# A change to a kernel

A Trainium2 kernel in raw Bass. Each change is traced through the code before it is run; then its result is given, and at the end why.

## The inputs

From the reference program:

~~~python
kernel_name = 'mk_gnn_preln_d4_gnn_r8_1b7988'
~~~

The reference program's inputs, by name, type and shape:

~~~text
x: float32 [6250, 128]
src: int32 [106250]
dst: int32 [106250]
edge_attr_128: float32 [106250, 128]
L0_gnn_W: float32 [128, 128]
L0_gnn_a: float32 [256]
L1_gnn_W1_w: float32 [128, 128]
L1_gnn_W1_b: float32 [128]
L1_gnn_W2_w: float32 [128, 128]
L1_gnn_W2_b: float32 [128]
L1_gnn_Watt_w: float32 [128, 128]
L1_gnn_Watt_b: float32 [128]
L1_gnn_a: float32 [256, 1]
L2_gnn_W_pre: float32 [128, 128]
L2_gnn_b_pre: float32 [128]
L2_gnn_W_conv: float32 [3, 128, 128]
L2_gnn_b_conv: float32 [3, 128]
L2_gnn_W_upd: float32 [3, 256, 128]
L2_gnn_b_upd: float32 [3, 128]
L3_gnn_W_f: float32 [384, 128]
L3_gnn_b_f: float32 [128]
L3_gnn_W_s: float32 [384, 128]
L3_gnn_b_s: float32 [128]
~~~

## The kernel

This version passes the check below. Parts that the changes do not touch are left out, as marked.

~~~python
from contextlib import ExitStack
import concourse.bass as bass
from concourse import mybir
F32 = mybir.dt.float32
BF16 = mybir.dt.bfloat16
I32 = mybir.dt.int32
ALU = mybir.AluOpType
ACT = mybir.ActivationFunctionType
AX = mybir.AxisListType
RMAX = bass.bass_isa.ReduceOp.max
P = 128
N = 6250
# ... lines 13 to 22 left out
U = 4
RING = 4
ARING = 10
TURNS = 2
TILES = 880
# ... lines 28 to 39 left out
TILES0 = 960
# ... lines 41 to 46 left out
NEAR = (0, 1, -1)
# ... lines 48 to 50 left out
WINDOWS = 25 + len(NEAR)
# ... lines 52 to 61 left out
SLAB = NB * 131 + 36
# ... lines 63 to 65 left out
def steps(eng, count, ring, lag, step, load=None, head=None):
# ... lines 67 to 98 left out
def gnn(nc, io, out):
    with ExitStack() as ctx:
# ... lines 101 to 115 left out
        slab_ab = sb("slab_ab", [P, 2 * SLAB])
        slab_a, slab_b = slab_ab[:, 0:SLAB], slab_ab[:, SLAB:2 * SLAB]
# ... lines 118 to 127 left out
        lane_bf = sb("lane_bf", [P, P], BF16)
        ones = sb("ones", [P, P])
        stats = sb("stats", [P, 4, NB])
        by_src = {"idx": slab_a[:, 0:TILES0].bitcast(I32), "lo": slab_a[:, TILES0:2 * TILES0],
                  "same": slab_a[:, 5000:5000 + TILES0], "words": slab_a[0:1, 6000:6000 + BATCHES0].bitcast(I32),
                  "count": BATCHES0}
# ... lines 134 to 140 left out
        by_dst = {"count": BATCHES, "idx": sb("dst_idx", [P, TILES], I32), "lo": sb("dst_lo", [P, TILES]),
# ... lines 142 to 159 left out
        for name, width in (("l0", W_ATT), ("l1", W_ATT), ("l1w2", D), ("pre", D), ("td", 2 * D),
                            ("u0", D), ("u1", D), ("u2", D)):
# ... lines 162 to 168 stand in the diff
                    pool.memset(tri[:], 1.0).then_inc(made, 1)
                    pool.iota(lane[:], pattern=[[1, P]], base=0, channel_multiplier=0,
                              allow_small_or_imprecise_dtypes=True).then_inc(made, 1)
                    pool.iota(lane_bf[:], pattern=[[1, P]], base=0, channel_multiplier=0,
# ... lines 173 to 176 left out
                    pool.affine_select(out=ident[:], in_=ident[:], compare_op=ALU.not_equal, fill=1.0, base=0,
# ... lines 178 to 187 left out
        def sort_views(home):
            work = slab_b
            col = lambda n: work[:, n * COLS:(n + 1) * COLS]
            return {"record": home[:, 0:COLS * REC].rearrange("p (c w) -> p c w", w=REC),
                    "slot": home[:, COLS * REC:COLS * (REC + 1)].bitcast(I32),
                    "key": col(0).bitcast(I32), "nbr": col(1).bitcast(I32), "blk": col(2), "mask": col(3),
# ... lines 194 to 196 left out
        base = sb("base", [P, 64])
# ... lines 198 to 207 left out
        dst_signs = slab_a[:, 4200:4264]
        lane_fours, lane_base = slab_a[:, 4264:4328], slab_a[:, 4328:4392]
        finds = slab_a[:, 4400:4900]
# ... lines 211 to 219 left out
        def send_groups(pool, placed, passed, chunks):
            for c in chunks:
                if placed is not None:
                    pool.wait_ge(placed, c + 1)
                    hold_wait(pool, passed)
                for j in range(c * 2 * CHUNK0, min(GROUPS, (c + 1) * 2 * CHUNK0)):
                    pool.indirect_dma_start(
                        out=grouped, out_offset=bass.IndirectOffsetOnAxis(ap=slot0[:, j:j + 1], axis=0),
# ... lines 228 to 230 left out
        def sort_sources(chunks):
            v = sort_views(slab_a)
# ... lines 233 to 241 left out
            def small(n):
                at[0] += n
                return slab_a[:, at[0] - n:at[0]]
# ... lines 245 to 251 left out
            tile_no, after = small(TILES0), small(TILES0)
            tb = rings[:, 2048:2048 + TILES0]
            tbi = rings[0:1, 3100:3100 + TILES0].bitcast(I32)
            HALF = 25
            loaded, ready, chain, cleared = (sem(f"s0_{n}") for n in ("loaded", "ready", "chain", "cleared"))
# ... lines 257 to 263 stand in the diff
                @block.sync
# ... lines 265 to 307 left out
                def _(dve):
                    count = [0]
                    def link(ins):
                        count[0] += 1
                        ins.then_inc(chain, 1)
                        dve.wait_ge(chain, count[0])
# ... lines 314 to 396 left out
                    for c in range(CHUNKS0):
# ... lines 398 to 405 left out
                        dve.tensor_tensor(slot0[:, js], slot_f[:, 0:n], group_no[:, js], ALU.add).then_inc(placed, 1)
                        dve.wait_ge(placed, c + 1)
# ... lines 408 to 423 left out
                def _(pe):
# ... lines 425 to 433 left out
                    pe.matmul(bas[:, 0:BLKS], number[0:BLKS, 1:2].to_broadcast([BLKS, P]),
# ... lines 435 to 439 left out
                    pe.matmul(til[:, 1, 0:TILES0 - 512], pk, after[0:BLKS, 512:TILES0], start=True, stop=True
                              ).then_inc(summed, 1)
                @block.gpsimd
                def _(pool):
# ... lines 444 to 449 left out
                    pool.iota(tile_no[:, :], pattern=[[1, TILES0]], base=0, channel_multiplier=0,
# ... lines 451 to 453 left out
                    pool.affine_select(out=pick[:], in_=pick[:], compare_op=ALU.not_equal, fill=0.0, base=0,
                                       pattern=[[0, P]], channel_multiplier=1).then_inc(picked, 1)
                    pool.wait_ge(picked, 1)
                    pool.affine_select(out=pick[:], in_=pick[:], compare_op=ALU.not_equal, fill=0.0, base=-BLKS,
                                       pattern=[[0, P]], channel_multiplier=1).then_inc(picked, 1)
                    pool.wait_ge(cleared, 16)
                    send_groups(pool, placed, passed, chunks)
        def place_edges(tag, key_in, nbr_in, home, order, with_loops, pool_program=None):
            v = sort_views(home)
            loaded, ready, chain = sem(f"{tag}_loaded"), sem(f"{tag}_ready"), sem(f"{tag}_chain")
            counted, placed, summed = sem(f"{tag}_counted"), sem(f"{tag}_placed"), sem(f"{tag}_summed")
# ... lines 465 to 468 left out
            past_end, tile_no = slab_h[:, 0:CHUNKS * P], slab_h[:, 1024:1024 + CHUNKS * P]
# ... lines 470 to 476 stand in the diff
                rno = local.enter_context(nc.psum_tensor(f"{tag}_rno", [P, 2, 512], F32))
# ... lines 478 to 494 left out
                def _(dve):
                    def body(dve):
                        count = [0]
                        def link(ins):
                            count[0] += 1
                            ins.then_inc(chain, 1)
                            dve.wait_ge(chain, count[0])
                        rec = v["record"]
                        def find_windows():
# ... lines 504 to 543 left out
                                link(dve.tensor_scalar(win_idx[0:BLKS, 25 + n:26 + n], high[0:BLKS, :], float(PER_TILE),
                                                       None, ALU.add))
                            link(dve.tensor_copy(win_idx[0:BLKS, 0:25], bas[0:BLKS, 320:345]))
                            link(dve.tensor_copy(win_idx[64:64 + BLKS, 0:24], bas[64:64 + BLKS, 320:344]))
                            dve.wait_ge(summed, 8)
                            link(dve.scalar_tensor_tensor(in_order[:, :], tot[:, 5:6], 0.0, fits[:, :],
                                                          ALU.is_equal, ALU.mult))
                        def low_numbers():
                            link(dve.tensor_single_scalar(v["int2"], v["key"], P - 1, ALU.bitwise_and))
                            link(dve.tensor_scalar(v["scan"], v["blk"], float(BLKS), -1000.0, ALU.is_equal, ALU.mult))
# ... lines 554 to 578 left out
                        def count_step(s, r):
                            if past(s, 2):
                                dve.wait_ge(masked, s - 1)
                            dve.tensor_scalar(v[("mask", "pos")[r]], v["blk"], lane[:, bass.ds(s, 1)], 0.0,
                                              ALU.is_equal, ALU.add, accum_out=cnt[:, bass.ds(s, 1)]).then_inc(masked, 1)
# ... lines 584 to 631 left out
                        dve.tensor_scalar(v["mask"][0:BUCKETS, 0:TILES - COLS], tile_no[0:BUCKETS, COLS:TILES],
                                          start[0:BUCKETS, 1:2], None, ALU.is_ge).then_inc(counted, 1)
# ... lines 634 to 647 left out
                        link(dve.tensor_copy(order["words"][:, :], quad[:, :, 0]))
                        for k in range(1, U):
                            link(dve.tensor_single_scalar(quad[:, :, k], quad[:, :, k], 8 * k, ALU.logical_shift_left))
                            link(dve.tensor_tensor(order["words"][:, :], order["words"][:, :], quad[:, :, k],
# ... lines 652 to 655 left out
                        def place_pair(i):
                            done = i * 6 + counts
                            pair = [(i * 2 + u, v[("mask", "mask2")[u]], v[("scan", "scan2")[u]]) for u in range(2)]
                            for u, (b, mask, scan) in enumerate(pair):
                                if past(i, 1):
                                    dve.wait_ge(masked, done - 1 + u)
                                dve.tensor_scalar(mask, v["blk"], lane[:, bass.ds(b, 1)], None, ALU.is_equal
                                                  ).then_inc(masked, 1)
                            for u, (b, mask, scan) in enumerate(pair):
                                dve.wait_ge(masked, done + 1 + u)
                                dve.tensor_tensor_scan(scan, mask, mask, base[:, bass.ds(b, 1)],
                                                       ALU.add, ALU.max).then_inc(masked, 1)
                            for u, (b, mask, scan) in enumerate(pair):
                                dve.wait_ge(masked, done + 3 + 2 * u)
                                hold_wait(dve, passed)
                                dve.copy_predicated(v["pos"], mask.bitcast(I32), scan).then_inc(masked, 1)
# ... lines 672 to 683 left out
                        with dve.If(is_in_order(dve) == 0):
                            low_numbers()
                            link(dve.tensor_tensor(v["mask"], v["key"], v["nbr"], ALU.is_equal))
                            link(dve.scalar_tensor_tensor(rec[:, :, 2], v["mask"], -1000.0, rec[:, :, 1],
                                                          ALU.mult, ALU.add))
                            dve.wait_ge(placed, 1)
                            link(dve.tensor_scalar(rec[:, :, 3], v["int"], float(E - 1), None, ALU.min))
                            place()
                    if with_loops:
                        body(dve)
                    else:
                        unordered(dve, body)
                @block.tensor
                def _(pe):
                    def body(pe):
# ... lines 699 to 709 left out
                        if with_loops:
# ... lines 711 to 714 left out
                            weight_of = bucket[0:BUCKETS, 6:7].to_broadcast([BUCKETS, P])
# ... lines 716 to 720 left out
                        pe.matmul(bas[:, 0:BUCKETS], start[0:BUCKETS, 2:3].to_broadcast([BUCKETS, P]),
# ... lines 722 to 727 left out
                        pe.matmul(til[:, 1, COLS - 512:TILES - 512], pk, v["mask"][0:BUCKETS, 0:TILES - COLS],
                                  start=True, stop=True).then_inc(summed, 1)
                        if with_loops:
                            pe.wait_ge(counted, 6)
                            pe.matmul(bas[:, 128:128 + BUCKETS], bucket[0:BUCKETS, 2:3].to_broadcast([BUCKETS, P]),
# ... lines 733 to 750 left out
                def _(pool):
                    def body(pool):
# ... lines 753 to 756 left out
                        if with_loops:
                            pool.iota(win_base[:, 0:25], pattern=[[2 * P, 25]], base=0, channel_multiplier=0,
                                      allow_small_or_imprecise_dtypes=True).then_inc(numbered, 1)
                            pool.iota(v["int"], pattern=[[1, COLS]], base=0, channel_multiplier=COLS).then_inc(placed, 1)
                        else:
                            pool.memset(pick[:], 1.0).then_inc(placed, 1)
                            pool.wait_ge(placed, 1)
# ... lines 764 to 776 left out
        def scatter(pool, tag, home, table, first=0, count=COLS // SU):
# ... lines 778 to 782 left out
            def step(s, r):
                if within(s, count):
# ... lines 785 to 787 left out
                    pool.tensor_copy(scatter_rec[:, r, :],
                                     record[:, bass.ds(s * (SU * REC) + first * SU * REC, SU * REC)])
                    pool.tensor_copy(scatter_slot[:, r, :], v["slot"][:, bass.ds(s * SU + first * SU, SU)]
                                     ).then_inc(staged, 1)
                if past(s, 1):
# ... lines 793 to 795 left out
                    for k in range(SU):
                        pool.indirect_dma_start(
                            out=target,
                            out_offset=bass.IndirectOffsetOnAxis(ap=scatter_slot[:, before, k:k + 1], axis=0),
                            in_=scatter_rec[:, before, k * REC:(k + 1) * REC], in_offset=None
                        ).then_inc(sent[before], 16)
            steps(pool, count, SR, 1, step)
            for r in range(SR):
                pool.wait_ge(sent[r], 16 * SU * (count // SR))
# ... lines 805 to 813 left out
        def is_in_order(eng):
            return nc.values_load_multi_w_load_instructions(
# ... lines 816 to 822 stand in the diff
                        scatter(pool, "ss", slab_acc, sorted_src)
                        scatter(pool, "sd", slab_a, sorted_dst)
        def load_destinations(pool_program):
            rowed, widened, turned, named = (sem(f"ld_{n}") for n in ("rowed", "widened", "turned", "named"))
            row_ints = slab_h[:, 0:CHUNKS * 2 * P].bitcast(I32)
            row_floats = slab_h[:, CHUNKS * 2 * P:CHUNKS * 4 * P]
# ... lines 829 to 835 stand in the diff
                    with pool.If(is_in_order(pool) == 1):
                        for c in range(CHUNKS):
                            pool.indirect_dma_start(
                                out=row_ints[:, c * 2 * P:(c + 1) * 2 * P], out_offset=None, in_=pairs,
                                in_offset=bass.IndirectOffsetOnAxis(ap=row_idx[:, c:c + 1], axis=0)
# ... lines 841 to 852 left out
                def _(dve):
                    with dve.If(is_in_order(dve) == 1):
# ... lines 855 to 859 left out
                        dve.scalar_tensor_tensor(by_dst["lo"][:, :], tile_block, -float(P), ends[0][:, 0:TILES],
# ... lines 861 to 864 left out
                        dve.scalar_tensor_tensor(by_dst["noloop"][:, :], loop, -1000.0, by_dst["lo"][:, :],
                                                 ALU.mult, ALU.add)
        def load_orders():
            got, widened, turned, named = (sem(f"ls_{n}") for n in ("got", "widened", "turned", "named"))
            raw = slab_b[:, 0:TILES * REC]
            words = raw.rearrange("p (t w) -> p t w", w=REC)
# ... lines 871 to 877 stand in the diff
                    with sp.If(is_in_order(sp) == 1):
                        sp.dma_start(packed.rearrange("p (c w) -> p c w", w=P),
                                     grouped[0:packs * P * PER_TILE, :].rearrange("(c p g) w -> p c (g w)", p=P, g=PER_TILE)
                                     ).then_inc(got, 16)
                    with sp.Else():
                        sp.dma_start(raw, sorted_src[:, 0:TILES * REC]).then_inc(got, 16)
                        sp.wait_ge(named, 1)
                        sp.dma_start(raw, sorted_dst[:, 0:TILES * REC]).then_inc(got, 16)
# ... lines 886 to 893 left out
                def _(dve):
                    with dve.If(is_in_order(dve) == 1):
                        dve.wait_ge(got, 16)
# ... lines 897 to 900 left out
                        dve.tensor_copy(whole, own_end[:, 0:TILES0]).then_inc(named, 1)
# ... lines 902 to 905 left out
                        dve.tensor_copy(by_src["lo"], low)
                    with dve.Else():
                        dve.memset(by_src["idx"][:, TILES:TILES0], 0)
                        dve.memset(by_src["lo"][:, TILES:TILES0], -1.0)
                        dve.memset(by_src["same"][:, TILES:TILES0], 1.0)
                        dve.memset(by_src["words"][:, BATCHES:BATCHES0], (BLKS - 1) * 0x01010101)
                        dve.wait_ge(got, 16)
                        dve.tensor_copy(by_src["idx"][:, 0:TILES], words[:, :, 0])
                        dve.tensor_copy(by_src["lo"][:, 0:TILES], words[:, :, 1]).then_inc(named, 1)
                        dve.wait_ge(got, 32)
                        dve.tensor_copy(by_dst["idx"][:, :], words[:, :, 0])
                        dve.tensor_copy(by_dst["lo"][:, :], words[:, :, 1])
                        dve.tensor_copy(by_dst["noloop"][:, :], words[:, :, 2])
                        dve.tensor_copy(by_dst["edge"][:, :], words[:, :, 3])
        def load_weights(pool_program=None):
            got, multiplied = sem("w_got"), sem("w_multiplied")
# ... lines 922 to 924 left out
            cols = slab_b[:, 260:264]
# ... lines 926 to 932 stand in the diff
                         (weights["l0"][:, 0:D], io["w0_t"]), (weights["l1"][:, 0:D], io["w1"]),
                         (weights["l1w2"][:, :], io["w2"]), (weights["pre"][:, :], io["wpre"]),
                         (cols[:, 0:1], io["batt"]), (cols[:, 1:4], io["bconv_t"])]
                for n in range(3):
                    loads += [(wct[:, n, :], io["wconv_t"][n]), (top[:, n, :], io["wupd"][n, 0:D, :]),
                              (weights[f"own{n}"][:, :], io["wupd"][n, D:2 * D, :]),
                              (biases[f"u{n}"][:, :], io["bupd"][n:n + 1, :].to_broadcast([P, D]))]
# ... lines 940 to 942 left out
                loads += [(biases["l1"][:, 0:D], io["b1"].to_broadcast([P, D])),
                          (biases["l1w2"][:, :], io["b2"].to_broadcast([P, D])),
                          (biases["pre"][:, :], io["bpre"].to_broadcast([P, D])),
                          (biases["td"][:, 0:D], io["bf"].to_broadcast([P, D])),
                          (biases["td"][:, D:2 * D], io["bs"].to_broadcast([P, D]))]
                @block.sync
                def _(sp):
                    for dst, src in loads:
                        sp.dma_start(dst, src).then_inc(got, 16)
                @block.tensor
                def _(pe):
                    pe.wait_ge(got, 16 * len(loads))
                    pe.matmul(ps[0][:, 0:2], w0, a01[:, 0:2], start=True, stop=True)
                    pe.matmul(ps[1][:, 0:2], w1t, a01[:, 2:4], start=True, stop=True)
                    pe.matmul(ps[1][:, 2:4], cols[:, 0:1].to_broadcast([P, P]), a01[:, 2:4], start=True, stop=True)
                    for n in range(3):
                        pe.matmul(ps[2 + n][:, 0:D], wct[:, n, :], top[:, n, :], start=True, stop=True)
                        last = pe.matmul(ps[2 + n][:, D:2 * D], cols[:, 1 + n:2 + n].to_broadcast([P, P]),
# ... lines 961 to 978 left out
        def norm(tag, pool_program=None):
            chain, rooted = sem(f"{tag}_chain"), sem(f"{tag}_rooted")
            sq = blocks(slab_b)
            mean, var, std, inv = (stats[:, i, :] for i in range(4))
# ... lines 983 to 989 stand in the diff
                    count = [0]
                    def link(ins):
                        count[0] += 1
                        ins.then_inc(chain, 1)
                        dve.wait_ge(chain, count[0])
# ... lines 995 to 1012 left out
        def dense(tag, sources, mats, bias, width, target=None, target2=None, table=None, relu=False,
# ... lines 1014 to 1020 left out
            tsb = [rows[:, 1024 + r * 512:1024 + r * 512 + ns * DB * D].rearrange("p (i f) -> p i f", f=P)
# ... lines 1022 to 1028 stand in the diff
                @block.scalar
                def _(act):
                    def body(act):
                        def step(s, r):
                            if within(s, DBATCHES):
                                if past(s, 2):
                                    act.wait_ge(turned, s - 1)
                                for i, src in enumerate(sources):
                                    last = act.activation(stage[r][:, i, :, :], src[:, bass.ds(s * DB, DB), :], ACT.Copy)
# ... lines 1038 to 1098 left out
                if table is not None:
                    trows = table.rearrange("(b p) f -> p b f", p=P)
                    @block.sync
                    def _(sp):
                        def body(sp):
                            def step(q, r):
                                sp.wait_ge(evacuated, q + 1)
                                src = oring[r] if target is None else target[:, bass.ds(q * DB, DB), :]
                                sp.dma_start(trows[:, bass.ds(q * DB, DB), :], src).then_inc(stored[r], 16)
# ... lines 1108 to 1111 left out
        def gathers(pool, tag, sources, freed, ring=RING):
            staged, passed = sem(f"{tag}_staged"), sem(f"{tag}_passed")
            def step(s, r):
                if within(s, BATCHES):
                    if past(s, ring):
                        for table, idx, stage, place, got in sources:
                            pool.wait_ge(got[r], (s // ring if isinstance(s, int) else (s - r) // ring) * (16 * U))
# ... lines 1119 to 1121 left out
                if past(s, 1):
# ... lines 1123 to 1127 left out
                    for k in range(U):
                        for table, idx, stage, place, got in sources:
# ... lines 1130 to 1132 left out
                            ).then_inc(got[before], 16)
            steps(pool, BATCHES, ring, 1, step, head=2)
        def feed(pool, tag, table, order, place, got, freed, ring=ARING):
            idx = order["idx"]
            staged, passed = sem(f"{tag}_staged"), sem(f"{tag}_passed")
            def fetch(half, turn):
                pool.tensor_copy(stage_idx[:, half * ARING:(half + 1) * ARING, :].rearrange("p r k -> p (r k)"),
                                 idx[:, bass.ds(turn * (ARING * U), ARING * U)]).then_inc(staged, 1)
            def turns(first, opening, closing):
                for half in range(TURNS):
                    turn = first + half
                    pool.wait_ge(staged, turn + 1)
                    for r in range(ARING):
# ... lines 1146 to 1151 left out
                        for k in range(U):
# ... lines 1153 to 1156 left out
                            ).then_inc(got[slot], 16)
# ... lines 1158 to 1163 left out
        def arrived(eng, got, s, r, per):
            ring = len(got)
            eng.wait_ge(got[r], (s // ring + 1) * per if isinstance(s, int) else (s - r) // ring * per + per)
        class Windows:
            def __init__(self):
                self.got, self.chain, self.ready, self.turned, self.taken = (
                    sem(f"wn_{n}") for n in ("got", "chain", "ready", "turned", "taken"))
# ... lines 1171 to 1173 left out
            def load(self, pool):
                rows_of = grouped
                for c in range(WINDOWS):
                    pool.indirect_dma_start(
                        out=self.raw[:, c * P:(c + 1) * P], out_offset=None, in_=rows_of,
                        in_offset=bass.IndirectOffsetOnAxis(ap=win_idx[:, c:c + 1], axis=0)).then_inc(self.got, 16)
            def groups(self, c, n):
                return [g for g in range(GRPS) if c <= 2 * g < min(c + n, 25)]
            def on_vector(self, dve, banks):
                count = [0]
                taken = [0]
                def link(ins):
                    count[0] += 1
                    ins.then_inc(self.chain, 1)
                    dve.wait_ge(self.chain, count[0])
# ... lines 1189 to 1192 left out
                with dve.If(is_in_order(dve) == 1):
                    link(dve.memset(late_bf[:, (GRPS - 1) * 2 * LATE:], -1.0))
                    dve.wait_ge(self.got, 16 * WINDOWS)
                    for n, (c, width) in enumerate(self.pieces):
# ... lines 1197 to 1209 left out
                        link(dve.tensor_tensor(columns(dst), columns(dst), win_base[:, c:c + width].unsqueeze(2)
                                               .to_broadcast([P, width, P]), ALU.subtract))
# ... lines 1212 to 1220 left out
                    for n, near in enumerate(NEAR):
                        dve.wait_ge(self.turned, GRPS + n + 1)
                        first = max(0, -near)
                        for h in range(2):
# ... lines 1225 to 1227 left out
                            dve.tensor_copy(near_numbers(slice(1, GRPS - 1))[:, :, n, 4 * h:4 * h + SPAN],
                                            turned[:, SPAN + near:BLKS - 1 + near].rearrange("p (g j) -> p g j", j=SPAN))
                            last = dve.tensor_copy(near_numbers(GRPS - 1)[:, n, 4 * h:4 * h + 1],
                                                   turned[:, BLKS - 1 + near:BLKS + near])
                        last.then_inc(self.taken, 1)
            def on_tensor(self, pe, banks):
                with pe.If(is_in_order(pe) == 1):
                    count = 0
                    for n, (c, width) in enumerate(self.pieces):
                        pe.wait_ge(self.ready, n + 1)
# ... lines 1238 to 1261 left out
        def attention(tag, table, order, own, sums, floor_at_zero, maxima=None, prelude=None):
            mask_ready, scored, leaky = sem(f"{tag}_mask"), sem(f"{tag}_scored"), sem(f"{tag}_leaky")
# ... lines 1264 to 1273 left out
            mask = [tiles4(work(U * P // 2).bitcast(BF16)) for _ in range(2)]
# ... lines 1275 to 1279 left out
            drop = [work(U) for _ in range(2)]
# ... lines 1281 to 1290 stand in the diff
                got = [sem(f"{tag}_got{r}") for r in range(ARING)]
                @block.gpsimd
                def _(pool):
                    feed(pool, tag, table, order, ring, got, mixed)
                @block.vector
# ... lines 1296 to 1301 stand in the diff
                    dve.memset(run[4], 0.0).then_inc(cleared, 1)
                    dve.wait_ge(cleared, 1)
                    load = BlockWords(nc, dve, order["words"], 4)
                    def step(s, rr, word):
# ... lines 1306 to 1315 stand in the diff
                            if not past(s, 4):
                                return
                            q = s - 4
                            acc = sums[:, bass.ds(block_of[k], 1), :].rearrange("p b f -> p (b f)")
                            dve.wait_ge(merged, q * U + k)
                            if maxima is not None:
                                dve.tensor_copy(maxima[:, bass.ds(block_of[k], 1)],
# ... lines 1323 to 1325 left out
                        if not (past(s, 1) and within(s, count + 1)):
# ... lines 1327 to 1331 left out
                        same = order["same"][:, bass.ds(q * U, U)]
# ... lines 1333 to 1360 left out
                def _(pe):
# ... lines 1362 to 1364 left out
                    def step(s, rr, word):
                        r = rr % 2
                        if within(s, count):
                            block_of = load.blocks(word)
                            pe.wait_ge(mask_ready, s + 1)
# ... lines 1370 to 1397 left out
                    steps(pe, count, ARING, 3, step, load)
                @block.scalar
                def _(act):
                    def step(s, rr):
                        r = rr % 2
                        if within(s, count):
# ... lines 1404 to 1407 left out
                        if past(s, 1) and within(s, count + 1):
# ... lines 1409 to 1426 left out
                    steps(act, count, ARING, 2, step)
        def spread(tag, table, sums, when=None):
            hot_ready, mixed, merged, cleared = (sem(f"{tag}_{n}") for n in ("hot", "mixed", "merged", "cleared"))
            wide = ARING * U * D
# ... lines 1431 to 1437 stand in the diff
                def _(pool):
                    def body(pool):
                        feed(pool, tag, table, by_dst, ring, got, mixed)
                    only(when, pool, body)
                @block.vector
                def _(dve):
                    def body(dve):
# ... lines 1445 to 1447 left out
                        def step(s, rr, word):
# ... lines 1449 to 1452 left out
                            for k in range(U):
                                if within(s, BATCHES):
                                    last = dve.tensor_scalar(hot[r][:, k, :], lane[:],
                                                             by_dst["noloop"][:, bass.ds(s * U + k, 1)], None,
# ... lines 1457 to 1459 left out
                                if past(s, 2):
                                    q = s - 2
                                    acc = sums[:, bass.ds(block_of[k], 1), :].rearrange("p b f -> p (b f)")
# ... lines 1463 to 1467 left out
                def _(pe):
                    def body(pe):
                        def step(s, rr):
                            r = rr % 2
                            pe.wait_ge(hot_ready, s + 1)
                            arrived(pe, got, s, rr, 16 * U)
# ... lines 1474 to 1482 left out
        remainder = slab_a[:, BLKS * P:BLKS * P + SPAN * P]
        lane2 = weights["l0"][:, 0:P].bitcast(BF16).rearrange("p (l e) -> p l e", e=2)
        def terms(parity):
            half = BLKS * P // 2
            return [slab[:, parity * half:(parity + 1) * half].bitcast(BF16) for slab in (slab_h, slab_a, slab_b)]
# ... lines 1488 to 1490 left out
        def first_state():
            turned, copied, made, biased, back = (sem(f"st_{n}") for n in ("turned", "copied", "made", "biased", "back"))
            high, left, middle, low = (sem(f"st_{n}") for n in ("high", "left", "middle", "low"))
            columns, named = sem("st_columns"), sem("st_named")
# ... lines 1495 to 1501 stand in the diff
                def _(pe):
# ... lines 1503 to 1557 left out
                def _(dve):
                    def body(dve):
# ... lines 1560 to 1562 left out
                        dve.tensor_copy(lane2, lane_bf[:].unsqueeze(2).to_broadcast([P, P, 2]))
                        for q in range(GRPS):
# ... lines 1565 to 1570 left out
                            dve.tensor_tensor(lo[:, span(q)], remainder[:, 0:narrow(q)], mid[:, span(q)], ALU.subtract
                                              ).then_inc(low, 1)
                    ordered_only(dve, body)
        def block_sums():
# ... lines 1575 to 1588 left out
            lanes = lane2.unsqueeze(1).to_broadcast([P, 4, P, 2])
            kept = rings[:, 0:AHEAD * KEEP * SPAN * P // 2].bitcast(BF16).rearrange("p (r f) -> p r f", f=SPAN * P)
# ... lines 1591 to 1597 stand in the diff
                @block.vector
                def _(dve):
                    def body(dve):
                        for t in range(PASSES * once + 30):
                            if t < once:
                                g, i = divmod(t, ITEMS)
                                in_pairs = lambda a: a.rearrange("p (x e) -> p x e", e=2).unsqueeze(2).to_broadcast(
                                    [P, 4, P, 2])
                                if i == max(0, first_near(g) - 3):
                                    if g:
                                        dve.wait_ge(built, (g - 1) * ITEMS + last_near(g - 1) + 1)
                                    for n in range(len(NEAR)):
                                        dve.tensor_tensor(hot_near[n], lanes, in_pairs(near_numbers(g)[:, n, :]),
# ... lines 1611 to 1613 left out
                                dve.tensor_tensor(hot[t % 3], lanes, in_pairs(pair_numbers(g)[:, i, :]),
# ... lines 1615 to 1755 left out
        def sort_edges(tag, edge_rows, table_t):
            turned, copied = sem(f"{tag}_turned"), sem(f"{tag}_copied")
# ... lines 1758 to 1764 stand in the diff
                def _(pool):
                    ordered = is_in_order(pool)
                    with pool.If(ordered == 0):
                        gathers(pool, tag, [(edge_rows, by_dst["edge"], stage_edge, ring, got)], turned)
                @block.tensor
                def _(pe):
                    def step(s, r):
                        arrived(pe, got, s, r, 16 * U)
# ... lines 1773 to 1791 left out
                def _(sp):
                    def step(s, r):
                        sp.wait_ge(copied, s + 1)
                        sp.dma_start(table_t[:, bass.ds(s * (U * P), U * P)], out_t[r]).then_inc(stored[r], 16)
# ... lines 1796 to 1800 left out
        def gated(tag, table, edge_t, sorted_t, own_both, sums):
# ... lines 1802 to 1809 left out
            in_pairs = lambda a: a.rearrange("p k (l e) -> p k l e", e=2)
            lanes = lambda a: a[:, :].rearrange("p (l e) -> p l e", e=2).unsqueeze(1).to_broadcast([P, U, P // 2, 2])
            lo_pairs = late[:, TILES:2 * TILES].bitcast(BF16).rearrange("p (t e) -> p t e", e=2)
# ... lines 1813 to 1821 left out
            soft = [tiles4(work(1024)) for _ in range(2)]
# ... lines 1823 to 1829 stand in the diff
                got, edge_got = ([sem(f"{tag}_{what}{r}") for r in range(RING)] for what in ("got", "edge_got"))
                @block.gpsimd
                def _(pool):
                    feed(pool, tag, table, by_dst, ring, got, joined, RING)
                @block.sync
                def _(sp):
                    def step(s, r):
                        if past(s, RING):
                            sp.wait_ge(projected, s - (RING - 1))
                        first = nc.values_load_multi_w_load_instructions(
                            by_dst["edge"][0:1, bass.ds(s * U, U)], engines=[sp.engine], min_val=0, max_val=E - P,
                            skip_runtime_bounds_check_because="the first edges are clamped to E - P")[1]
                        for k in range(U):
                            sp.dma_start(ering[:, r, k, :], edge_t[:, bass.ds(first[k], P)]
                                         ).then_inc(edge_got[r], 16)
                    def sorted_step(s, r):
                        if past(s, RING):
                            sp.wait_ge(projected, s - (RING - 1))
                        for k in range(U):
                            sp.dma_start(ering[:, r, k, :], sorted_t[:, bass.ds(s * (U * P) + k * P, P)]
# ... lines 1850 to 1853 left out
                    with sp.Else():
                        steps(sp, BATCHES, RING, 0, sorted_step)
                @block.vector
                def _(dve):
                    dve.memset(sums, 0.0).then_inc(cleared, 1)
                    dve.tensor_copy(lo_pairs, by_dst["lo"][:, :].unsqueeze(2).to_broadcast([P, TILES, 2])
# ... lines 1860 to 1862 left out
                    def numbers(s):
                        return lo_pairs[:, bass.ds(s * U, U), :].unsqueeze(2).to_broadcast([P, U, P // 2, 2])
                    def step(s, r4, word):
                        r = r4 % 2
                        block_of = load.blocks(word) if past(s, 5) else None
                        def merge(*tiles):
                            for k in tiles if past(s, 5) else ():
                                acc = sums[:, bass.ds(block_of[k], 1), :].rearrange("p b f -> p (b f)")
# ... lines 1871 to 1904 left out
                def _(pe):
                    load = BlockWords(nc, pe, by_dst["words"], 1)
                    def step(s, r4, word):
# ... lines 1908 to 1916 left out
                        if past(s, 1) and within(s, BATCHES + 1):
# ... lines 1918 to 1923 left out
                            for k in range(U):
                                pe.matmul(zp[c][:, k, :], ering[:, (r4 - 1) % RING, k, :], weights["edge"][:, :],
                                          start=True, stop=False)
                                last = pe.matmul(
                                    zp[c][:, k, :], hot_t[c][:, k, :],
                                    own_both[:, bass.ds(block_of[k], 1), :].rearrange("p b f -> p (b f)"),
# ... lines 1930 to 1943 left out
                def _(act):
# ... lines 1945 to 1969 left out
                            act.activation(hot[r4], hot_bf[r], ACT.Copy).then_inc(widened, 1)
# ... lines 1971 to 1977 stand in the diff
                        count = [0]
                        def link(ins):
                            count[0] += 1
                            ins.then_inc(chain, 1)
                            dve.wait_ge(chain, count[0])
# ... lines 1983 to 1994 left out
        spread_out = lambda a: a.unsqueeze(2).to_broadcast([P, BLKS, D])
# ... lines 1996 to 2002 left out
        place_edges("pd", io["dst"], io["src"], slab_a, by_dst, True, pool_program=sent_beside(SENT[0], SENT[1]))
# ... lines 2004 to 2070 left out
        state = blocks(slab_a)
# ... lines 2072 to 2084 left out
        dense("d3d", [h_v], [weights["td"]], biases["td"], 2 * D, target=own_both)
        by_node("f3", lambda dve, link: link(dve.tensor_tensor(x_v, x_v, h_v, ALU.add)))
# ... lines 2087 to 2093 stand in the diff
            @block.sync
            def _(sp):
# ... lines 2096 to 2130 left out
~~~

## The check

Each version is built for the chip and then run in the instruction-level simulator with its race detector on. The run must end, and the outputs must be finite and agree with the reference within bounds. A version can fail by a data race, a semaphore race, a deadlock, NaN or inf, wrong values, a read of memory that it has not written, or a refusal by the build. The simulator fills memory that was never written with NaN and refuses most reads of bytes that still belong to an earlier tile.

## Change 1, to the kernel above

~~~diff
--- before.py
+++ after.py
@@ -162,7 +162,7 @@
             biases[name] = sb(f"b_{name}", [P, width])
         def constants():
             made = sem("c_made")
-            with nc.Block() as block:
+            with nc.Block(no_gpsimd_drain=True) as block:
                 @block.gpsimd
                 def _(pool):
                     pool.memset(ident[:], 0.0).then_inc(made, 1)
@@ -257,7 +257,7 @@
             made, signed, counted, summed = (sem(f"s0_{n}") for n in ("made", "signed", "counted", "summed"))
             masked, placed, passed, listed = (sem(f"s0_{n}") for n in ("masked", "placed", "passed", "listed"))
             picked = sem("s0_picked")
-            with ExitStack() as local, nc.Block() as block:
+            with ExitStack() as local, nc.Block(no_gpsimd_drain=True) as block:
                 tot = local.enter_context(nc.psum_tensor("s0_tot", [P, 512], F32))
                 bas = local.enter_context(nc.psum_tensor("s0_bas", [P, 512], F32))
                 til = local.enter_context(nc.psum_tensor("s0_til", [P, 2, 512], F32))
@@ -470,7 +470,7 @@
             row_no = slab_h[0:1, 2048:2048 + TILES]
             nowhere = slab_h[0:1, 3072:3072 + P].bitcast(I32)
             last_i, last_f = slab_h[:, 3300:3301].bitcast(I32), slab_h[:, 3301:3302]
-            with ExitStack() as local, nc.Block() as block:
+            with ExitStack() as local, nc.Block(no_gpsimd_drain=True) as block:
                 tot = local.enter_context(nc.psum_tensor(f"{tag}_tot", [P, 512], F32))
                 bas = local.enter_context(nc.psum_tensor(f"{tag}_bas", [P, 512], F32))
                 til = local.enter_context(nc.psum_tensor(f"{tag}_til", [P, 2, 512], F32))
@@ -816,7 +816,7 @@
                 in_order[0:1, 0:1], engines=[eng.engine], min_val=0, max_val=1,
                 skip_runtime_bounds_check_because="it is the outcome of a comparison")[1][0]
         def scatter_unordered():
-            with nc.Block() as block:
+            with nc.Block(no_gpsimd_drain=True) as block:
                 @block.gpsimd
                 def _(pool):
                     with pool.If(is_in_order(pool) == 0):
@@ -829,7 +829,7 @@
             nbr = slab_b[:, 0:TILES]
             loop = slab_b[:, TILES:2 * TILES]
             tile_block = rows2[:, 0:TILES]
-            with ExitStack() as local, nc.Block() as block:
+            with ExitStack() as local, nc.Block(no_gpsimd_drain=True) as block:
                 ends = [local.enter_context(nc.psum_tensor(f"ld_end{i}", [P, 1024], F32)) for i in range(2)]
                 @block.gpsimd
                 def _(pool):
@@ -871,7 +871,7 @@
             packs = -(-TILES0 // P)
             packed, loose = slab_b[:, 0:packs * P].bitcast(I32), slab_b[:, packs * P:2 * packs * P]
             whole, low = (slab_b[:, n * packs * P:n * packs * P + TILES0].bitcast(I32) for n in (2, 3))
-            with ExitStack() as local, nc.Block() as block:
+            with ExitStack() as local, nc.Block(no_gpsimd_drain=True) as block:
                 own_end = local.enter_context(nc.psum_tensor("ls_own", [P, 1024], F32))
                 @block.sync
                 def _(sp):
@@ -926,7 +926,7 @@
             wct = slab_b[:, 512:896].rearrange("p (n f) -> p n f", f=D)
             top = slab_b[:, 896:1280].rearrange("p (n f) -> p n f", f=D)
             filled = sem("w_filled")
-            with ExitStack() as local, nc.Block() as block:
+            with ExitStack() as local, nc.Block(no_gpsimd_drain=True) as block:
                 beside(block, pool_program)
                 ps = [local.enter_context(nc.psum_tensor(f"w_ps{i}", [P, 512], F32)) for i in range(5)]
                 loads = [(w0, io["w0"]), (w1t, io["watt_t"]), (a01[:, 0:2], io["a0"]), (a01[:, 2:4], io["a1"]),
@@ -983,7 +983,7 @@
             wide = lambda a: a.unsqueeze(2).to_broadcast([P, a.shape[1], D])
             halves = (slice(0, NB // 2), slice(NB // 2, NB))
             squared = sem(f"{tag}_squared")
-            with nc.Block() as block:
+            with nc.Block(no_gpsimd_drain=True) as block:
                 beside(block, pool_program)
                 @block.vector
                 def _(dve):
@@ -1022,7 +1022,7 @@
                    for r in range(2)]
             oring = [rows[:, 2048 + r * 512:2048 + r * 512 + DB * width].rearrange("p (u f) -> p u f", u=DB)
                      for r in range(2)]
-            with ExitStack() as local, nc.Block() as block:
+            with ExitStack() as local, nc.Block(no_gpsimd_drain=True) as block:
                 beside(block, pool_program)
                 tp = [local.enter_context(nc.psum_tensor(f"{tag}_tp{r}", [P, 4, P], F32)) for r in range(2)]
                 op = [local.enter_context(nc.psum_tensor(f"{tag}_op{r}", [P, DB, 256], F32)) for r in range(2)]
@@ -1281,10 +1281,12 @@
             minus = [work(U) for _ in range(2)]
             decay = [work(U) for _ in range(5)]
             op0 = ALU.mult if floor_at_zero else ALU.add
-            lanes_bf = lane_bf[:].unsqueeze(1).to_broadcast([P, U, P])
+            in_pairs = lambda a: a.rearrange("p k (l e) -> p k l e", e=2)
+            lanes_bf = lane_bf[:, :].rearrange("p (l e) -> p l e", e=2).unsqueeze(1).to_broadcast([P, U, P // 2, 2])
             K = 4
             count = order["count"]
-            with ExitStack() as local, nc.Block() as block:
+            lo_pairs = slab_a[:, 2 * TILES0:2 * TILES0 + count * U].bitcast(BF16).rearrange("p (t e) -> p t e", e=2)
+            with ExitStack() as local, nc.Block(no_gpsimd_drain=True) as block:
                 xp = [local.enter_context(nc.psum_tensor(f"{tag}_x{r}", [P, U, P], F32)) for r in range(2)]
                 tp = local.enter_context(nc.psum_tensor(f"{tag}_t", [P, U, P], F32))
                 op = [local.enter_context(nc.psum_tensor(f"{tag}_o{r}", [P, U, 256], F32)) for r in range(2)]
@@ -1296,6 +1298,7 @@
                 def _(dve):
                     if prelude:
                         prelude.on_vector(dve, xp)
+                    dve.tensor_copy(lo_pairs, order["lo"][:, 0:count * U].unsqueeze(2).to_broadcast([P, count * U, 2]))
                     dve.memset(sums, 0.0)
                     if maxima is not None:
                         dve.memset(maxima, FAR)
@@ -1306,10 +1309,10 @@
                         r = rr % 2
                         block_of = load.blocks(word) if past(s, 4) else None
                         if within(s, count):
-                            lo = order["lo"][:, bass.ds(s * U, U)].unsqueeze(2).to_broadcast([P, U, P])
+                            lo = lo_pairs[:, bass.ds(s * U, U), :].unsqueeze(2).to_broadcast([P, U, P // 2, 2])
                             if past(s, 2):
                                 dve.wait_ge(scored, s - 1)
-                            dve.tensor_tensor(mask[r], lanes_bf, lo, ALU.not_equal).then_inc(mask_ready, 1)
+                            dve.tensor_tensor(in_pairs(mask[r]), lanes_bf, lo, ALU.not_equal).then_inc(mask_ready, 1)
                         if past(s, 4):
                             dve.wait_ge(mixed, s - 3)
                         def merge(k):
@@ -1431,7 +1434,7 @@
             ring = rings[:, 0:wide].rearrange("p (r k f) -> p r k f", r=ARING, k=U)
             hot = [rings[:, wide + r * U * P:wide + (r + 1) * U * P].rearrange("p (k e) -> p k e", k=U)
                    for r in range(2)]
-            with ExitStack() as local, nc.Block() as block:
+            with ExitStack() as local, nc.Block(no_gpsimd_drain=True) as block:
                 op = [local.enter_context(nc.psum_tensor(f"{tag}_o{r}", [P, U, D], F32)) for r in range(2)]
                 got = [sem(f"{tag}_got{r}") for r in range(ARING)]
                 @block.gpsimd
@@ -1495,7 +1498,7 @@
             hi, mid, lo = terms(0)
             h_t = [rings[:, r * 512:(r + 1) * 512] for r in range(2)]
             span = lambda g: slice(g * SPAN * P, g * SPAN * P + narrow(g))
-            with ExitStack() as local, nc.Block() as block:
+            with ExitStack() as local, nc.Block(no_gpsimd_drain=True) as block:
                 hp, up, tp = ([local.enter_context(nc.psum_tensor(f"st_{n}{r}", [P, SPAN * P], F32)) for r in range(2)]
                               for n in "hut")
                 @block.tensor
@@ -1591,7 +1594,7 @@
             def ended(t, after):
                 g, beyond = divmod(t - after, ITEMS)
                 return g - 1 if beyond == 0 and 1 <= g <= PASSES * GRPS else None
-            with ExitStack() as local, nc.Block() as block:
+            with ExitStack() as local, nc.Block(no_gpsimd_drain=True) as block:
                 cp, ap = ([local.enter_context(nc.psum_tensor(f"bs_{n}{r}", [P, SPAN * P], F32)) for r in range(2)]
                           for n in "ca")
                 up, tp = (local.enter_context(nc.psum_tensor(f"bs_{n}", [P, SPAN * P], F32)) for n in "ut")
@@ -1758,7 +1761,7 @@
             stored = [sem(f"{tag}_stored{r}") for r in range(2)]
             ring = rows[:, 0:RING * U * D].rearrange("p (r k f) -> p r k f", r=RING, k=U)
             out_t = [rows2[:, r * U * P:(r + 1) * U * P] for r in range(2)]
-            with ExitStack() as local, nc.Block() as block:
+            with ExitStack() as local, nc.Block(no_gpsimd_drain=True) as block:
                 tp = [local.enter_context(nc.psum_tensor(f"{tag}_t{r}", [P, U, P], F32)) for r in range(2)]
                 got = [sem(f"{tag}_got{r}") for r in range(RING)]
                 @block.gpsimd
@@ -1823,7 +1826,7 @@
             both = [tiles4(work(1024)) for _ in range(2)]
             gate = [a[:, :, 0:D] for a in soft]
             core = [a[:, :, D:2 * D] for a in soft]
-            with ExitStack() as local, nc.Block() as block:
+            with ExitStack() as local, nc.Block(no_gpsimd_drain=True) as block:
                 tp = [local.enter_context(nc.psum_tensor(f"{tag}_t{r}", [P, U, P], F32)) for r in range(2)]
                 zp = [local.enter_context(nc.psum_tensor(f"{tag}_z{r}", [P, U, 2 * D], F32)) for r in range(2)]
                 op = [local.enter_context(nc.psum_tensor(f"{tag}_o{r}", [P, U, D], F32)) for r in range(2)]
@@ -1971,7 +1974,7 @@
                     steps(act, BATCHES, RING, 3, step)
         def by_node(tag, program, pool_program=None, act_program=None, when=None):
             chain = sem(f"{tag}_chain")
-            with nc.Block() as block:
+            with nc.Block(no_gpsimd_drain=True) as block:
                 @block.vector
                 def _(dve):
                     def body(dve):
@@ -2087,7 +2090,7 @@
         sort_edges("se", io["edge"], sorted_edge_t)
         gated("g3", tab3, io["edge_t"], sorted_edge_t, own_both, sums2)
         written, summed3 = sem("written"), sem("summed3")
-        with nc.Block() as block:
+        with nc.Block(no_gpsimd_drain=True) as block:
             @block.vector
             def _(dve):
                 dve.tensor_tensor(x_v, x_v, sums2, ALU.add).then_inc(summed3, 1)
~~~

### Trace

1. Hunks in order.
- `constants`, `sort_sources`, `place_edges`, `scatter_unordered`, `load_destinations`, `load_orders`, `load_weights`, `norm` and `dense`: each `nc.Block()` becomes `nc.Block(no_gpsimd_drain=True)`.
- `attention`: the same flag. Also `lanes_bf` becomes a paired view, and `lo_pairs` is a new bf16 view at `slab_a[:, 2 * TILES0:2 * TILES0 + count * U]`. A new DVE `tensor_copy` fills it, and the mask compare reads it in place of `order["lo"]`.
- `spread`, `first_state`, `block_sums`, `sort_edges`, `gated`, `by_node` and the last block: the flag only.

2. `constants`. Pool writes `ident`, `tri`, `lane` and `lane_bf`, each with `.then_inc(made, 1)`. Without the drain, could a later block read `lane` while Pool still writes? The affine_select on `ident` reads what the memset wrote, so a wait on `made` belongs among the omitted lines. Whether a last wait covers the last writer lies in 178 to 187, which are left out. The increments are attached to the engine instructions, so they are true completions if waited on. This stays open.

3. `sort_sources`. The Pool tail is `pool.wait_ge(picked, 1)`, a second affine_select with `.then_inc(picked, 1)`, `pool.wait_ge(cleared, 16)`, then `send_groups`. `pick` feeds the PE matmuls through `pk`, and the PE wait is in left-out lines. If PE waits for picked at 2, the Pool write is ordered by that semaphore and the drain adds nothing. The DMAs in `send_groups` follow `pool.wait_ge(placed, c + 1)`. Their increments and the waits for `grouped` are in 228 to 230 and elsewhere, unseen. These groups are also sent beside later blocks by `sent_beside(SENT[0], SENT[1])`, so their completion is designed to reach across blocks. The Trainium skill's DMA page says only the full completion count shows landed data. An engine drain is not described there as waiting for DMAs.

4. `place_edges`. `pool.iota(v["int"], ...)` increments `placed`, and DVE has `dve.wait_ge(placed, 1)` before it reads `v["int"]`. The iota of `win_base` increments `numbered`, whose waiter is not printed. `win_base` is read in `Windows.on_vector`, in a later block. Pool executes more after that iota, so does something observe it? The iota of `v["int"]` comes behind it on Pool, and DVE waits for that one. The GPSIMD page warns that different cores are not ordered by program order, yet the completion signal joins all eight cores, and each core takes its instructions in FIFO order. A completed later instruction therefore implies the earlier one for each core. That closes it in the `If == 0` arm. For the ordered arm the deciding wait is unseen.

5. `scatter_unordered`. The trip at s writes `scatter_rec` and `scatter_slot`, with `staged` on the second copy. The end runs `for r in range(SR): pool.wait_ge(sent[r], 16 * SU * (count // SR))`. So Pool itself observes every DMA before leaving, and both DRAM tables are complete at the barrier.

6. `load_destinations`, `sort_edges`, `attention`, `spread` and `gated` use Pool for gathers.
- In `feed`, the copy to `stage_idx` increments `staged`, and Pool waits `staged >= turn + 1` before issuing. For turns 0 and 1 the waits are 1 and 2.
- Each batch adds 16*U = 64 to `got[r]`, and consumers wait through `arrived(..., 16 * U)`. For s=0 that is 64, for s=10 it is 128 on slot 0, and for s=239 it is (23+1)*64 = 1536 on slot 9.
- The last batches are consumed by an engine still in the block, so the gather has landed and has read its indices before that engine reaches the end. The next block's write of `stage_idx` follows.

7. `load_weights`, `norm`, `dense` and `by_node` may host a `pool_program`. The printed one sends groups, and its DMA sources `slot0` and the records must outlive it. The earlier code issued those same DMAs beside the same blocks. Their completion wait is not printed, so nothing printed shows a missing one.

8. `lo_pairs` space. For by_src the count is 240, as TILES0=960 and U=4, so the range is 1920:2880 fp32, which is 1920 bf16, or [P, 960, 2]. The destination of the copy is [P, 960, 2], and the source `order["lo"][:, 0:960]` broadcasts to the same. For a count of 220 the range is 1920:2800.
- Neighbours in slab_a are idx 0:960, lo 960:1920, same 5000:5960 and words 6000:6240. None overlaps.
- The scratch names `dst_signs` at 4200 and `finds` at 4400:4900 lie beyond 2880.
- Does `work` or the `raw` of `Windows` lie in 1920:2880? Those lines are left out. A 28*128 = 3584-wide `raw` starting at 1920 would run to 5504, over `same`. Its place is not settled by print.

9. Order of the new copy. DVE runs `tensor_copy(lo_pairs)`, `memset(sums)`, perhaps the maxima memset, then `dve.memset(run[4], 0.0).then_inc(cleared, 1)` and `dve.wait_ge(cleared, 1)`. The copy has no increment of its own; can the mask at s=0 read it stale? DVE is strict FIFO, so completion of the `run[4]` memset follows completion of the copy, and the wait precedes the first step. The only reader is DVE. `order["lo"]` is not written in this block.

10. Shapes and legality. `in_pairs(mask[r])` takes [P, 4, 128] to [P, 4, 64, 2]. `lanes_bf` is [P, 64, 2] unsqueezed and broadcast to [P, 4, 64, 2]. `lo` at s takes tiles 4s to 4s+3, [P, 4, 2] to [P, 4, 64, 2] with a zero step on l. At s=239 it covers 956:960, in bounds. Each operand has a partition dimension and three free dimensions, bf16 in SBUF. Element (k, 2l+e) compares lane 2l+e with lo[k], since both pair members hold the same value. The 4-byte start is met, as slab_a is fp32.

11. Values. Lane numbers 0 to 127 are exact in bf16, and so is the filler -1. A large negative marker may round, but never into 0 to 127. The mask stays bf16 0/1, as before. `mask_ready` still gets one increment per batch, and the `scored` wait s-1 is unchanged, guarding reuse of `mask[r]` at s=2.

12. Weighing. The rewritten compare is equivalent, in bounds and ordered. The riskiest new access is the first read of `lo_pairs`, closed by `dve.wait_ge(cleared, 1)`. The remaining risks are a Pool write at a block's end with no waiter (`constants` or `win_base`) and an unseen tenant of slab_a 1920:2880. Either would show as a data race or wrong values. The printed lines give Pool work its own semaphores, so the forecast is a pass.

Verdict before the run: it passes the check (chance of passing: 77 in 100).

### Result

The version failed with a data race.

~~~text
RaceCondition: Single-core race (core 0)
WRITE(slab_ab) without proper synchronization with prior op WRITE(slab_ab) which is Pool instruction #72, but this WRITE is only synchronized with Pool instructions through #71.
Prior Instruction I-1315 :  PL Iota out=[dt.int32@slab_ab_set+11840:[[13696, 128], [1, 832]]] pattern=[[1, 832]] base=0 channel_multiplier=832  update:S[pd_placed]++1
Current Instruction I-1691 : ACT Activation wait:S[n0_chain]>=4 out=[dt.float32@slab_ab_set+10176:[[13696, 128], [1, 3328]]] in=[dt.float32@slab_h_set+3328:[[6848, 128], [1, 3328]], 0, 1, 0] func=ActivationFunctionType.Square  update:S[n0_squared]++1
~~~

## Trying a fix

Pool instruction #72 writes 832 int32 columns of `slab_ab` at 11840 = 6848 + 6 * 832, which is `v["int"]` in `slab_b`, and raises `pd_placed`. The `n0` Square on ACT writes 10176 to 13503, so it covers them, and knows Pool only through #71. The one printed wait for that iota is `dve.wait_ge(placed, 1)` inside `dve.If(is_in_order(dve) == 0)`. An ordered graph skips it; the drain at the end of the block had ordered the write, and `no_gpsimd_drain=True` in `place_edges` removed that. A repair must observe the iota on both paths before the block ends. A wait on Pool directly behind it does so and needs no change in the DVE arms. #71 is likely the `win_base` iota, already observed. `scatter` waits for its own DMAs; no other printed Pool tail shows the slip.

~~~diff
--- before.py
+++ after.py
@@ -759,4 +759,5 @@
                                       allow_small_or_imprecise_dtypes=True).then_inc(numbered, 1)
                             pool.iota(v["int"], pattern=[[1, COLS]], base=0, channel_multiplier=COLS).then_inc(placed, 1)
+                            pool.wait_ge(placed, 1)
                         else:
                             pool.memset(pick[:], 1.0).then_inc(placed, 1)
~~~

Pool now reaches the barrier at the block's end only after the iota has completed, so the ACT write in `n0` is ordered behind it. The count stays 1, and the iota precedes the wait, so no deadlock arises. Later increments of `placed` follow either this wait or the DVE wait for the same increment. The main risk is another undrained Pool write in left-out lines, or a left-out tenant of the `lo_pairs` range, that this first race hid. Chance of passing: 77 in 100.

The patched version passed the check.

The run confirms that the `placed` wait on Pool closes the reported race; it proves nothing beyond this path through the program, and no chip ran it. The cure gives up only the overlap of the iota with Pool's next work in that block. "no other printed Pool tail shows the slip" is too wide: the one printed wait for the gathers of `Windows.load`, `dve.wait_ge(self.got, 16 * WINDOWS)`, stands in an `If == 1` arm. "A repair must observe the iota on both paths before the block ends" is too strict: a wait for its completion in a later block, ahead of the write in `n0`, would order it as well. The reading of #71 and of later increments of `placed` guesses at left-out lines.

## Why change 1 failed

A Pool write is ordered for a later block only where something waits for its completion on the path that runs. The race report shows this write without that order, and the Trainium skill's GPSIMD page agrees that completion gates only what waits on the semaphore. Before the change the block's Pool drain covered this iota. Harm on a chip is unclear: no completion order on a chip is printed, and no chip run shows a late write.

The trace in hindsight. Step 4 went wrong. It asked about `win_base` and used `v["int"]` merely as its proof of order, closed that "in the `If == 0` arm" and called the ordered arm's wait unseen. The iota is issued under `if with_loops:`, whichever arm DVE takes, so this Pool write itself was never followed to a later writer.

Step 6 listed `attention`, `load_destinations` and `sort_edges` among the users of Pool gathers but followed only the gathers of `feed`. The gathers of `Windows.load` increment `self.got`, whose only printed wait stands in the `If == 1` arm of `on_vector`. The call of `load` is left out, so whether the other arm needs a wait is not settled by print, and the run does not report those gathers.

Step 7 treated `norm` only as a host of Pool programs and did not visit `sq = blocks(slab_b)`, the reuse of `work = slab_b` from `sort_views`. Step 12 then listed Pool writes with no waiter as `constants` or `win_base` and left out `v["int"]`. Those two are not reported. The patch leaves their lines alone, but its wait also stands behind the `win_base` iota on Pool, so the pass does not show that this iota was ordered without it. Step 12 also rested its forecast on Pool work having its own semaphores; an increment orders nothing where no wait for it runs. The arithmetic of steps 6 and 8 recounts correctly.

To carry over. When a block's Pool drain is removed, look for each later use of bytes that Pool reads or writes there which conflicts with that access. On every path that reaches the use, a wait, on Pool or elsewhere, or an explicit drain of Pool must order Pool's completion before it. A wait inside one arm of a runtime `If` does not serve the other arm, even where that arm never reads the value.
